# A change to a kernel

A Trainium2 kernel in raw Bass. Each change is traced through the code before it is run; then its result is given, and at the end why.

## The inputs

From the reference program:

~~~python
kernel_name = 'mk_macaron_d1_jaxref_r8_9f1245'
~~~

The reference program's inputs, by name, type and shape:

~~~text
L0_attn_hidden_states: float32 [16, 256, 128]
L0_attn_rel_pos: float32 [1]
L0_attn_Wq: float32 [128, 128]
L0_attn_Wk: float32 [128, 128]
L0_attn_Wv: float32 [128, 128]
L0_attn_Wo: float32 [128, 128]
L0_ffn_router_w: float32 [128, 8]
L0_ffn_router_b: float32 [8]
L0_ffn_W1: float32 [8, 128, 512]
L0_ffn_b1: float32 [8, 512]
L0_ffn_W2: float32 [8, 512, 128]
L0_ffn_b2: float32 [8, 128]
~~~

## The kernel

This version passes the check below. Parts that the changes do not touch are left out, as marked.

~~~python
from contextlib import ExitStack
import concourse.bass as bass
from concourse import mybir
FP32 = mybir.dt.float32
FP32R = mybir.dt.float32r
BF16 = mybir.dt.bfloat16
I32 = mybir.dt.int32
U32 = mybir.dt.uint32
ALU = mybir.AluOpType
ACT = mybir.ActivationFunctionType
AXX = mybir.AxisListType.X
SEQS, SEQ_LEN, D = 16, 256, 128
EXPERTS, FF = 8, 512
HEADS = 8
HEAD_DIM = D // HEADS
EPS = 1e-5
TILE = 128
ROWS = SEQS * SEQ_LEN
ROW_TILES = ROWS // TILE
PAIR = SEQ_LEN // TILE
PAIRS = ROW_TILES // PAIR
TOP_K = 2
PICKS = TOP_K * ROW_TILES
FF_CHUNKS = FF // TILE
SLOT_TILES = PICKS + EXPERTS - 1
EXPERT_STEP = FF + FF_CHUNKS
WEIGHT_LOADS = 2 * EXPERTS + 7
HOT = 8
FAR_BELOW = -3.0e38
AHEAD = 7
NOWHERE = float(1 << 20)
CONST_COLUMNS = {}
# ... lines 33 to 38 left out
CONST_WIDTH = _at
class Step:
    def __init__(self, c, turn=None, unroll=1):
        self.c, self.turn, self.unroll = c, turn, unroll
    @property
    def n(self):
        return self.c if self.turn is None else self.turn * self.unroll + self.c
    def after(self, k):
        return Step(self.c + k, self.turn, self.unroll)
    def within(self, count):
        return self.turn is not None or 0 <= self.c < count
    def slot(self, ring):
        return self.c % ring
    def round(self, ring):
        return self.c // ring if self.turn is None else self.turn * (self.unroll // ring) + self.c // ring
def wait_step(eng, sem, step, per=1):
    if step.turn is None and step.c < 0:
        return
    eng.wait_ge(sem, (step.n + 1) * per)
def wait_slot(eng, sems, step, per=16):
    if step.turn is None and step.c < 0:
        return
    ring = len(sems)
    eng.wait_ge(sems[step.slot(ring)], (step.round(ring) + 1) * per)
def run_steps(eng, count, unroll, lag, lead, body, group=None, tail=0):
    first = unroll + lag
    turns = max(0, (count - lead - tail - first) // unroll)
    for c in range(-lead, first):
        body(Step(c))
    if turns:
        with eng.Fori(0, turns) as turn:
            if group is not None:
                group(Step(first, turn, unroll))
            for c in range(first, first + unroll):
                body(Step(c, turn, unroll))
    for c in range(first + turns * unroll, count + lag):
        body(Step(c))
def build(nc, x_in, router_w, router_b, W1, b1, W2, b2, Wq, Wk, Wv, Wo, consts_in, score_decay_in, out):
    ctx = ExitStack()
    with ctx:
        def sb(name, shape, dt=FP32):
            return ctx.enter_context(nc.sbuf_tensor(name, shape, dt))
        def psum(name, width):
            return ctx.enter_context(nc.psum_tensor(name, [TILE, width], FP32))
        def sem(name):
            return ctx.enter_context(nc.semaphore(name))
        def sems(names, suffix):
            return {n: sem(f"{n}_{suffix}") for n in names.split()}
        def ring(name, count):
            return [sem(f"{name}_{i}") for i in range(count)]
        norm_rows = nc.dram_tensor("norm_rows", (ROWS, D), FP32, kind="Internal").ap()
        pick_rows = nc.dram_tensor("pick_rows", (TOP_K * ROWS, D), FP32, kind="Internal").ap()
        slot_rows = nc.dram_tensor("slot_rows", (SLOT_TILES * TILE, D), FP32, kind="Internal").ap()
# ... lines 92 to 99 left out
        bias_router = sb("bias_router", [TILE, EXPERTS])
        w1 = sb("w1", [D, EXPERTS * EXPERT_STEP])
        w2 = sb("w2", [TILE, EXPERTS * EXPERT_STEP])
        bias2 = sb("bias2", [TILE, EXPERTS * EXPERT_STEP])
        bias1_rows = sb("bias1_rows", [EXPERTS * FF_CHUNKS, TILE])
# ... lines 105 to 118 left out
        def per_expert(name, dt=FP32):
            return sb(name, [TILE, ROW_TILES, EXPERTS], dt)
        best = sb("best", [TILE, TOP_K, ROW_TILES])
        is_best = per_expert("is_best")
        ranked = per_expert("ranked")
# ... lines 124 to 134 left out
        place = per_expert("place")
        place_f = sb("place_f", [TILE, ROW_TILES, TOP_K])
        place_i = sb("place_i", [TILE, PICKS], I32)
        place_part_i = sb("place_part_i", [TILE, 2, PICKS], I32)
# ... lines 139 to 141 left out
        gap_sum = sb("gap_sum", [TILE, ROW_TILES])
        gate = sb("gate", [TILE, TOP_K, ROW_TILES])
        place_high_bf = sb("place_high_bf", [TILE, PICKS], BF16)
        q_or_hot = sb("q_or_hot", [TILE, 2 * HEADS * SEQ_LEN])
# ... lines 146 to 151 left out
        slot_row_f = sb("slot_row_f", [TILE, SLOT_TILES])
        slot_row_sum = sb("slot_row_sum", [TILE, SLOT_TILES])
        slot_row_i = sb("slot_row_i", [TILE, SLOT_TILES], I32)
        spare = sb("spare", [TILE, SLOT_TILES])
        slot_table = sb("slot_table", [TILE, SLOT_TILES + AHEAD, 2], U32)
        past_end = sb("past_end", [TILE, SLOT_TILES, EXPERTS - 1])
        tile_start = sb("tile_start", [TILE, SLOT_TILES])
        tile_expert_f = sb("tile_expert_f", [TILE, SLOT_TILES])
        expert_offset = sb("expert_offset", [TILE, SLOT_TILES], I32)
        row_index = sb("row_index", [TILE, 4 * 2], U32)
        got = sb("got", [TILE, 4, D])
        got_t = sb("got_t", [D, 2, TILE])
        w1_now = sb("w1_now", [D, 2, EXPERT_STEP])
        hidden_t = sb("hidden_t", [TILE, 2, FF])
        result = sb("result", [TILE, 4, D])
        back_index = sb("back_index", [TILE, 2 * PAIR * TOP_K], U32)
        back = sb("back", [TILE, 4, PAIR, TOP_K, D])
        q_blocks = q_or_hot[:, :].rearrange("p (u h i) -> p u h i", u=2, h=HEADS)
        k_t = sb("k_t", [D, 2, SEQ_LEN])
        q_later = sb("q_later", [D, 2, TILE])
        k_first = sb("k_first", [TILE, 2, D])
        V_STEP = TILE + HEAD_DIM
        v_blocks = sb("v_blocks", [TILE, 2, PAIR, HEADS * V_STEP])
        state = sb("state", [D, 2, D])
        weights = sb("weights", [TILE, PAIR, HEADS * TILE])
        o_t = sb("o_t", [D, SEQ_LEN])
        def v_diagonal(u, c):
            return v_blocks[:, u, c, :].rearrange("p (h s) -> p h s", s=V_STEP)[:, :, 0:HEAD_DIM]
        bank01, bank23 = psum("bank01", 1024), psum("bank23", 1024)
        bank4, bank5, bank6, bank7 = (psum(f"bank{i}", 512) for i in range(4, 8))
        ps_scores = [bank01, bank23]
        ps_got_t = [bank01[:, 0:TILE], bank01[:, 512:512 + TILE]]
        ps_hidden_t = [bank4, bank5]
        ps_result = [bank6[:, 0:D], bank7[:, 0:D]]
        consts_loaded, router_loaded, weights_loaded = sem("consts_loaded"), sem("router_loaded"), sem("weights_loaded")
        x_loaded, x_rest_loaded = sem("x_loaded"), sem("x_rest_loaded")
        consts_ready, bias1_ps, bias1_ready = sem("consts_ready"), sem("bias1_ps"), sem("bias1_ready")
        router_zeroed, table_zeroed, v_zeroed = sem("router_zeroed"), sem("table_zeroed"), sem("v_zeroed")
        prep = [sems("stats_done moments_done var_ready inv_ready dev_ready offset_ready norm_ready norm_t_ps "
                     "norm_t_ready "
                     "logits_ps logits_ready", f"prep{f}") for f in range(2)]
        rows_stored = [ring(f"rows_stored_prep{f}", 2) for f in range(2)]
        route = [sems("chain picked ranks_ps gap_ready exp_ready high_ready column_ready base_ready low_ready "
                      "table_ps rows_ready experts_ready", f"route{f}") for f in range(2)]
        expert = [sems("index_copied got_t_ps got_t_ready w1_copied hidden_t_ps hidden_t_ready result_ps "
                       "result_ready", f"ffn{f}") for f in range(2)]
        gathered = [ring(f"gathered_ffn{f}", 4) for f in range(2)]
        result_stored = [ring(f"result_stored_ffn{f}", 4) for f in range(2)]
        back_gathered, back_loaded = ring("back_gathered", 2), ring("back_loaded", 4)
        comb = [sems("index_copied first_added added", f"back{f}") for f in range(2)]
        att = sems("stats_done moments_done var_ready inv_ready dev_ready offset_ready norm_ready norm_t_ps "
                   "norm_t_ready qkv_ps k_ready kv_ready q_later_ready state_ps state_ready scores_ps0 scores_ps1 weights_ready0 "
                   "weights_ready1 o_ps o_ready proj_ps x_ready", "att")
        out_stored = ring("out_stored", 2)
        SCORES_PS = [att["scores_ps0"], att["scores_ps1"]]
        WEIGHTS_READY = [att["weights_ready0"], att["weights_ready1"]]
        def x_pair(step):
            return x[:, bass.ds(step.n * (PAIR * D), PAIR * D)]
        block = ctx.enter_context(nc.Block())
        @block.sync
        def _(sp):
            def rows_of(a, b):
                return x_in[a:b, :, :].rearrange("b (t p) d -> p (b t) d", p=TILE)
            sp.dma_start(x[:, 0:4 * PAIR * D].rearrange("p (t d) -> p t d", d=D), rows_of(0, 4)).then_inc(x_loaded, 16)
            sp.dma_start(x[:, 4 * PAIR * D:].rearrange("p (t d) -> p t d", d=D), rows_of(4, SEQS))\
              .then_inc(x_rest_loaded, 16)
            def store_norm(f, b, which):
                wait_step(sp, prep[f]["norm_ready"], b)
                sp.dma_start(norm_rows.rearrange("(p c) d -> p (c d)", p=TILE)[:, bass.ds(b.n * (PAIR * D), PAIR * D)],
                             norm[:, which, b.slot(2), :]).then_inc(rows_stored[f][b.slot(2)], 16)
            def store_and_load(e):
                b = Step(e.c * 2, e.turn, e.unroll * 2)
                store_norm(0, b, 1)
                sp.dma_start(w1[:, bass.ds(e.n * EXPERT_STEP, FF)], W1[bass.ds(e.n, 1), :, :].rearrange("e p f -> p (e f)"))\
                  .then_inc(weights_loaded, 16)
                store_norm(0, b.after(1), 1)
                sp.dma_start(w2[:, bass.ds(e.n * EXPERT_STEP, FF)].rearrange("p (c d) -> p c d", d=D),
                             W2[bass.ds(e.n, 1), :, :].rearrange("e (c p) d -> p (e c) d", p=TILE))\
                  .then_inc(weights_loaded, 16)
            def store_result(f, j):
                wait_step(sp, expert[f]["result_ready"], j)
                sp.dma_start(slot_rows[bass.ds(j.n * TILE, TILE), :], result[:, j.slot(4), :])\
                  .then_inc(result_stored[f][j.slot(4)], 16)
            def load_back(b):
                wait_step(sp, comb[1]["added"], b.after(-4), PAIR)
                sp.dma_start(back[:, b.slot(4), :, :, :].rearrange("p t k d -> p (t k d)"),
                             pick_rows.rearrange("(p c) d -> p (c d)", p=TILE)
                             [:, bass.ds(b.n * (PAIR * TOP_K * D), PAIR * TOP_K * D)])\
                  .then_inc(back_loaded[b.slot(4)], 16)
            def store_out(b):
                wait_step(sp, comb[1]["added"], b, PAIR)
                sp.dma_start(out[bass.ds(b.n, 1), :, :].rearrange("b (t p) d -> p (b t) d", p=TILE),
                             x_pair(b).rearrange("p (t d) -> p t d", d=D)).then_inc(out_stored[b.slot(2)], 16)
            def last_step(b):
                if b.after(3).within(PAIRS):
                    load_back(b.after(3))
                if b.within(PAIRS):
                    store_out(b)
            run_steps(sp, EXPERTS, 1, 0, 0, store_and_load)
            sp.dma_start(bias1_rows[:, :], b1.rearrange("e (c p) -> (e c) p", p=TILE)).then_inc(weights_loaded, 16)
            sp.dma_start(bias2[:, :].rearrange("p (e f) -> p e f", e=EXPERTS)[:, :, 0:D],
                         b2.rearrange("e d -> (e d)").partition_broadcast(TILE)
                           .rearrange("p (e d) -> p e d", e=EXPERTS)).then_inc(weights_loaded, 16)
            for w, source in ((w_q[:, :], Wq), (w_kv[:, 0:D], Wk), (w_kv[:, D:2 * D], Wv), (w_o[:, :], Wo),
                              (score_decay[:, :], score_decay_in)):
                sp.dma_start(w, source).then_inc(weights_loaded, 16)
            run_steps(sp, SLOT_TILES, 4, 0, 0, lambda j: store_result(0, j))
            run_steps(sp, PAIRS, 2, 0, 0, lambda b: store_norm(1, b, 1))
            for s in range(4):
                sp.wait_ge(result_stored[1][s], len(range(s, SLOT_TILES, 4)) * 16)
            run_steps(sp, PAIRS, 4, 0, 3, last_step)
            for s in range(2):
                sp.wait_ge(out_stored[s], PAIRS // 2 * 16)
        @block.gpsimd
        def _(pool):
            nc.gpsimd.memset(slot_table[:, :, :].rearrange("p j c -> p (j c)"), 0).then_inc(table_zeroed, 1)
            nc.gpsimd.memset(v_blocks[:, :, :, :].rearrange("p a b c -> p (a b c)"), 0.0).then_inc(v_zeroed, 1)
            def copy_row_index(f, j):
                nc.gpsimd.tensor_copy(row_index[:, j.slot(4) * 2:j.slot(4) * 2 + 2],
                                      slot_table[:, bass.ds(j.n, 1), :].rearrange("p a c -> p (a c)"))\
                  .then_inc(expert[f]["index_copied"], 1)
            def gather_tile(f, j):
                n = j.slot(4) * 2
                nc.gpsimd.indirect_dma_start(
                    out=got[:, j.slot(4), :], out_offset=None, in_=norm_rows,
                    in_offset=bass.IndirectOffsetOnAxis(ap=row_index[:, n:n + 1], axis=0))\
                  .then_inc(gathered[f][j.slot(4)], 16)
            def gather_step(j):
                wait_step(pool, expert[0]["index_copied"], j)
                wait_step(pool, expert[0]["got_t_ps"], j.after(-4))
                if j.after(1).within(SLOT_TILES):
                    wait_slot(pool, gathered[0], j.after(1 - 4))
                    copy_row_index(0, j.after(1))
                gather_tile(0, j)
            def gather_scatter_step(j):
                done = j.after(-AHEAD)
                wait_step(pool, expert[1]["index_copied"], j)
                if j.within(SLOT_TILES):
                    wait_step(pool, expert[1]["got_t_ps"], j.after(-4))
                if done.within(SLOT_TILES):
                    wait_step(pool, expert[1]["result_ready"], done)
                if j.after(1).within(SLOT_TILES + AHEAD):
                    if j.after(1 - 4).within(SLOT_TILES):
                        wait_slot(pool, gathered[1], j.after(1 - 4))
                    wait_slot(pool, result_stored[1], done.after(1 - 4))
                    copy_row_index(1, j.after(1))
                if j.within(SLOT_TILES):
                    gather_tile(1, j)
                if done.within(SLOT_TILES):
                    n = j.slot(4) * 2 + 1
                    nc.gpsimd.indirect_dma_start(
                        out=pick_rows, out_offset=bass.IndirectOffsetOnAxis(ap=row_index[:, n:n + 1], axis=0),
                        in_=result[:, done.slot(4), :], in_offset=None, bounds_check=TOP_K * ROWS - 1,
                        oob_is_err=False).then_inc(result_stored[1][done.slot(4)], 16)
            def copy_back_index(b):
                u = b.slot(2)
                nc.gpsimd.tensor_copy(back_index[:, u * 4:u * 4 + 4],
                                      place_i[:, bass.ds(b.n * (PAIR * TOP_K), PAIR * TOP_K)].bitcast(U32))\
                  .then_inc(comb[0]["index_copied"], 1)
            def gather_back(b):
                u = b.slot(2)
                wait_step(pool, comb[0]["index_copied"], b)
                wait_step(pool, comb[0]["added"], b.after(-2), PAIR)
                if b.after(1).within(PAIRS):
                    wait_slot(pool, back_gathered, b.after(1 - 2), 16 * 4)
                    copy_back_index(b.after(1))
                for t in range(PAIR):
                    for k in range(TOP_K):
                        n = u * 4 + t * TOP_K + k
                        nc.gpsimd.indirect_dma_start(
                            out=back[:, u, t, k, :], out_offset=None, in_=slot_rows,
                            in_offset=bass.IndirectOffsetOnAxis(ap=back_index[:, n:n + 1], axis=0))\
                          .then_inc(back_gathered[u], 16)
            def table_and_rows(f):
                pool.wait_ge(route[f]["rows_ready"], 1)
                for s in range(2):
                    pool.wait_ge(rows_stored[f][s], PAIRS // 2 * 16)
            def column_numbers(f):
                def group(g):
                    u = g.slot(2)
                    wait_step(pool, route[f]["high_ready"], g)
                    wait_step(pool, route[f]["table_ps"], g.after(-2))
                    nc.gpsimd.tensor_tensor(high_value[:, u, :, 0, :], high_hot[:, u, :, :],
                                            column_bf[:, bass.ds(g.n * HOT, HOT)].unsqueeze(2)
                                            .to_broadcast([TILE, HOT, SLOT_TILES]), ALU.mult)\
                      .then_inc(route[f]["column_ready"], 1)
                run_steps(pool, PICKS // HOT, 2, 0, 0, group)
            column_numbers(0)
            table_and_rows(0)
            copy_row_index(0, Step(0))
            run_steps(pool, SLOT_TILES, 4, 0, 0, gather_step, tail=1)
            for s in range(4):
                pool.wait_ge(result_stored[0][s], len(range(s, SLOT_TILES, 4)) * 16)
            copy_back_index(Step(0))
            run_steps(pool, PAIRS, 2, 0, 0, gather_back, tail=1)
            column_numbers(1)
            table_and_rows(1)
            copy_row_index(1, Step(0))
            run_steps(pool, SLOT_TILES, 4, 8, 0, lambda j: gather_scatter_step(j)
                      if j.within(SLOT_TILES + AHEAD) else None)
        @block.scalar
        def _(act):
            act.dma_start(consts[:, :], consts_in).then_inc(consts_loaded, 16)
            act.dma_start(w_router[:, 0:EXPERTS], router_w).then_inc(router_loaded, 16)
            act.dma_start(bias_router[:, :], router_b.partition_broadcast(TILE)).then_inc(router_loaded, 16)
            def invert_deviation(s, b, which):
                u = b.slot(2)
                wait_step(act, s["inv_ready"], b)
                nc.scalar.activation(inv_dev[:, which, u, :], inv_var[:, which, u, :], ACT.Sqrt)\
                  .then_inc(s["dev_ready"], 1)
            def normalise(s, b, which, reader, stored=None):
                u = b.slot(2)
                wait_step(act, s["offset_ready"], b)
                wait_step(act, reader, b.after(-2))
                if stored is not None:
                    wait_slot(act, stored, b.after(-2))
                for t in range(PAIR):
                    last = nc.scalar.activation(norm[:, which, u, t * D:(t + 1) * D],
                                                x[:, bass.ds((b.n * PAIR + t) * D, D)], ACT.Identity,
                                                bias=offset_dev[:, which, u, t:t + 1],
                                                scale=inv_dev[:, which, u, t:t + 1])
                last.then_inc(s["norm_ready"], 1)
            def copy_norm_t(s, b, which, ps, readers):
                wait_step(act, s["norm_t_ps"], b)
                wait_step(act, readers, b.after(-2))
                nc.scalar.activation(norm_t[:, which, b.slot(2), :], ps, ACT.Copy)\
                  .then_inc(s["norm_t_ready"], 1)
            def first_prep(b):
                if b.after(1).within(PAIRS):
                    normalise(prep[0], b.after(1), 1, prep[0]["norm_t_ps"], rows_stored[0])
                if b.after(2).within(PAIRS):
                    invert_deviation(prep[0], b.after(2), 1)
                if b.within(PAIRS):
                    copy_norm_t(prep[0], b, 1, (bank6, bank7)[b.slot(2)][:, 0:SEQ_LEN], prep[0]["logits_ps"])
            def exp_gap(f):
                act.wait_ge(route[f]["gap_ready"], 1)
                nc.scalar.activation(gap_exp[:, :], gap[:, :], ACT.Exp).then_inc(route[f]["exp_ready"], 1)
            def pick_bases(f):
                def group(g):
                    u = g.slot(2)
                    wait_step(act, route[f]["high_ready"], g)
                    wait_step(act, route[f]["table_ps"], g.after(-2))
                    nc.scalar.activation(high_value[:, u, :, 1, :], high_hot[:, u, :, :], ACT.Copy,
                                         scale=const["pick_base"]).then_inc(route[f]["base_ready"], 1)
                run_steps(act, PICKS // HOT, 2, 0, 0, group)
            def copy_got_t(f, j):
                wait_step(act, expert[f]["got_t_ps"], j)
                wait_step(act, expert[f]["hidden_t_ps"], j.after(-2))
                nc.scalar.activation(got_t[:, j.slot(2), :], ps_got_t[j.slot(2)], ACT.Copy)\
                  .then_inc(expert[f]["got_t_ready"], 1)
            def relu_tile(f, j):
                u = j.slot(2)
                wait_step(act, expert[f]["hidden_t_ps"], j)
                wait_step(act, expert[f]["result_ps"], j.after(-2))
                for c in range(FF_CHUNKS):
                    last = nc.scalar.activation(hidden_t[:, u, c * TILE:(c + 1) * TILE],
                                                ps_hidden_t[u][:, c * TILE:(c + 1) * TILE], ACT.Relu,
                                                bias=w1_now[:, u, FF + c:FF + c + 1])
                last.then_inc(expert[f]["hidden_t_ready"], 1)
            def expert_step(f, s):
                if s.after(1).within(SLOT_TILES):
                    relu_tile(f, s.after(1))
                if s.after(3).within(SLOT_TILES):
                    copy_got_t(f, s.after(3))
            def copy_queries(b):
                u = b.slot(2)
                wait_step(act, att["qkv_ps"], b)
                wait_step(act, SCORES_PS[1], b.after(-2))
                for h in range(HEADS):
                    nc.scalar.activation(q_blocks[:, u, h, :], bank4[:, 0:SEQ_LEN], ACT.Copy,
                                         scale=const["head_rows"][:, h:h + 1])
                nc.scalar.activation(k_t[:, u, :], bank4[:, SEQ_LEN:2 * SEQ_LEN], ACT.Copy)\
                  .then_inc(att["k_ready"], 1)
            def copy_o(b):
                wait_step(act, att["o_ps"], b)
                wait_step(act, att["proj_ps"], b.after(-1))
                nc.scalar.activation(o_t[:, :], bank7[:, 0:SEQ_LEN], ACT.Copy).then_inc(att["o_ready"], 1)
            def middle(s):
                if s.after(-1).within(PAIRS):
                    invert_deviation(prep[1], s.after(-1), 1)
# ... lines 432 to 453 left out
        def _(dve):
# ... lines 455 to 460 left out
            nc.vector.tensor_copy(before_bf[:, :], const["before"])
# ... lines 462 to 464 left out
            def carry_wait():
                nc.vector.memset(wait_carrier[:, :], 0.0)
# ... lines 467 to 482 left out
            def scale_mean(s, b, which):
                u = b.slot(2)
                wait_step(dve, s["dev_ready"], b)
                wait_step(dve, s["norm_ready"], b.after(-2))
                nc.vector.scalar_tensor_tensor(offset_dev[:, which, u, :], moments[:, which, u, :, 0], -1.0,
                                               inv_dev[:, which, u, :], ALU.mult, ALU.mult)\
                  .then_inc(s["offset_ready"], 1)
            def add_router_bias(s, b, ps):
                wait_step(dve, s["logits_ps"], b)
                nc.vector.tensor_tensor(
                    logits[:, bass.ds(b.n * PAIR, PAIR), :],
                    ps.rearrange("p (t c) -> p t c", t=PAIR)[:, :, 0:EXPERTS],
                    bias_router[:, :].unsqueeze(1).to_broadcast([TILE, PAIR, EXPERTS]), ALU.add)\
                  .then_inc(s["logits_ready"], 1)
            def first_prep(b):
                if b.turn is None and b.c + 2 == 4:
                    dve.wait_ge(x_rest_loaded, 16)
                if b.after(1).within(PAIRS):
                    scale_mean(prep[0], b.after(1), 1)
                if b.after(2).within(PAIRS):
                    take_stats(prep[0], b.after(2), 1)
                if b.after(-1).within(PAIRS):
                    add_router_bias(prep[0], b.after(-1),
                                    (bank6, bank7)[b.after(-1).slot(2)][:, SEQ_LEN:2 * SEQ_LEN])
            def route_rows(f):
                r = route[f]
                done = [0]
                def link(ins):
                    done[0] += 1
                    ins.then_inc(r["chain"], 1)
                    dve.wait_ge(r["chain"], done[0])
                def over_experts(a):
                    return a.unsqueeze(2).to_broadcast([TILE, ROW_TILES, EXPERTS])
# ... lines 516 to 536 left out
                link(nc.vector.tensor_tensor_scan(running[:, :], ones_row[:, :],
                                                  counts[:, :, :].rearrange("p e t -> p (e t)"), 0.0,
                                                  ALU.mult, ALU.add))
                running_e = running[:, :].rearrange("p (e t) -> p e t", e=EXPERTS)
                nc.vector.tensor_copy(total[:, 1:EXPERTS + 1], running_e[:, :, ROW_TILES - 1])
                link(nc.vector.tensor_tensor(counts[:, :, :], running_e, counts[:, :, :], ALU.subtract))
                link(nc.vector.scalar_tensor_tensor(padded_i[:, :], total[:, 1:EXPERTS + 1], float(TILE - 1),
                                                    total[:, 0:EXPERTS], ALU.add, ALU.subtract))
                link(nc.vector.tensor_scalar(padded_i[:, :], padded_i[:, :], -TILE, None, ALU.bitwise_and))
                link(nc.vector.tensor_copy(padded_f[:, :], padded_i[:, :]))
                link(nc.vector.tensor_tensor_scan(ends[:, 1:EXPERTS + 1], ones_row[:, 0:EXPERTS], padded_f[:, :],
                                                  0.0, ALU.mult, ALU.add))
                link(nc.vector.tensor_tensor(shift[:, :], ends[:, 0:EXPERTS], total[:, 0:EXPERTS], ALU.subtract))
                link(nc.vector.tensor_tensor(counts[:, :, :], counts[:, :, :],
                                             shift[:, :].unsqueeze(2).to_broadcast([TILE, EXPERTS, ROW_TILES]),
                                             ALU.add))
                link(nc.vector.tensor_tensor(place[:, :, :],
                                             bank4[:, 0:256].rearrange("p (t e) -> p t e", e=EXPERTS),
                                             counts[:, :, :].rearrange("p e t -> p t e"), ALU.add))
                for k in range(TOP_K):
                    link(nc.vector.tensor_tensor(ranked[:, :, :], pick[k][:, :, :], place[:, :, :], ALU.mult))
                    link(nc.vector.tensor_reduce(place_f[:, :, k], ranked[:, :, :], AXX, ALU.add))
                link(nc.vector.tensor_copy(place_i[:, :], place_f[:, :, :].rearrange("p t k -> p (t k)")))
                nc.vector.tensor_scalar(place_part_i[:, 0, :], place_i[:, :], TILE - 1, None, ALU.bitwise_and)
# ... lines 561 to 564 left out
                def hot_group(g):
                    u = g.slot(2)
                    wait_step(dve, r["table_ps"], g.after(-2))
                    nc.vector.tensor_tensor(high_hot[:, u, :, :],
                                            column_bf[:, 0:SLOT_TILES].unsqueeze(1).to_broadcast([TILE, HOT, SLOT_TILES]),
                                            place_high_bf[:, bass.ds(g.n * HOT, HOT)].unsqueeze(2)
                                            .to_broadcast([TILE, HOT, SLOT_TILES]), ALU.is_equal)\
                      .then_inc(r["high_ready"], 1)
                    for i in range(HOT):
                        last = nc.vector.tensor_scalar(low_hot[:, u, i, :], column_bf[:, :],
                                                       place_low[:, bass.ds(g.n * HOT + i, 1)], None, ALU.is_equal)
                    last.then_inc(r["low_ready"], 1)
                run_steps(dve, PICKS // HOT, 2, 0, 0, hot_group)
                dve.wait_ge(table_zeroed, 1)
                dve.wait_ge(r["table_ps"], PICKS // HOT)
                link(nc.vector.tensor_copy(slot_row_f[:, :], bank5[:, 0:SLOT_TILES]))
                link(nc.vector.tensor_tensor(slot_row_sum[:, :], slot_row_f[:, :],
                                             bank5[:, SLOT_TILES:2 * SLOT_TILES], ALU.add))
                link(nc.vector.tensor_scalar(slot_row_i[:, :], slot_row_sum[:, :], -float(PICKS), 0.0, ALU.add,
                                             ALU.max))
                if f == 1:
                    link(nc.vector.tensor_scalar(spare[:, :], slot_row_sum[:, :], 0.0, NOWHERE, ALU.is_equal,
                                                 ALU.mult))
                    nc.vector.scalar_tensor_tensor(slot_table[:, AHEAD:, 1], slot_row_sum[:, :], -float(PICKS), spare[:, :],
                                                   ALU.add, ALU.add)
                nc.vector.tensor_scalar(slot_table[:, 0:SLOT_TILES, 0].bitcast(I32), slot_row_i[:, :],
                                        TOP_K.bit_length() - 1, None, ALU.logical_shift_right).then_inc(r["rows_ready"], 1)
                link(nc.vector.tensor_tensor(
                    past_end[:, :, :], tile_start[:, :].unsqueeze(2).to_broadcast([TILE, SLOT_TILES, EXPERTS - 1]),
                    ends[:, 1:EXPERTS].unsqueeze(1).to_broadcast([TILE, SLOT_TILES, EXPERTS - 1]), ALU.is_ge))
                link(nc.vector.tensor_reduce(tile_expert_f[:, :], past_end[:, :, :], AXX, ALU.add))
                nc.vector.tensor_scalar(expert_offset[:, :], tile_expert_f[:, :], float(EXPERT_STEP), None, ALU.mult)\
                  .then_inc(r["experts_ready"], 1)
                dve.wait_ge(r["exp_ready"], 1)
                link(nc.vector.tensor_scalar(gap_sum[:, :], gap_exp[:, :], 2.0, 2.0, ALU.mult, ALU.add))
                link(nc.vector.reciprocal(gate[:, 0, :], gap_sum[:, :]))
                link(nc.vector.tensor_tensor(gate[:, 1, :], gate[:, 0, :], gap_exp[:, :], ALU.mult))
            offsets = {}
            def load_offsets(first, count):
                _, values = nc.values_load_multi_w_load_instructions(
                    expert_offset[0:1, bass.ds(first.n, count)], engines=[mybir.EngineType.DVE], min_val=0,
                    max_val=(EXPERTS - 1) * EXPERT_STEP,
                    skip_runtime_bounds_check_because="a sum of EXPERTS - 1 comparisons times EXPERT_STEP")
                for i in range(count):
                    offsets[first.turn is None, first.c + i] = values[i]
            def offset(j):
                key = (j.turn is None, j.c)
                if key not in offsets:
                    load_offsets(j, 1)
                return offsets[key]
            def copy_w1(f, j):
                at = offset(j)
                wait_step(dve, expert[f]["hidden_t_ready"], j.after(-2))
                nc.vector.tensor_copy(w1_now[:, j.slot(2), :], w1[:, bass.ds(at, EXPERT_STEP)])\
                  .then_inc(expert[f]["w1_copied"], 1)
            def add_bias2(f, j):
                at = offset(j)
                wait_step(dve, expert[f]["result_ps"], j)
                wait_slot(dve, result_stored[f], j.after(-4))
                nc.vector.tensor_tensor(result[:, j.slot(4), :], ps_result[j.slot(2)], bias2[:, bass.ds(at, D)],
                                        ALU.add).then_inc(expert[f]["result_ready"], 1)
            def expert_step(f, s):
                if s.within(SLOT_TILES):
                    add_bias2(f, s)
                if s.after(3).within(SLOT_TILES):
                    copy_w1(f, s.after(3))
            def run_experts(f):
                offsets.clear()
                run_steps(dve, SLOT_TILES, 4, 0, 3, lambda s: expert_step(f, s),
                          group=lambda first: load_offsets(first, 7))
            def add_pick(f, k, b):
                u = b.slot(2) if f == 0 else b.slot(4)
                if k:
                    wait_step(dve, comb[f]["first_added"], b, PAIR)
                elif f == 0:
                    wait_slot(dve, back_gathered, b, 16 * 4)
                else:
                    wait_slot(dve, back_loaded, b)
                for t in range(PAIR):
                    row = x[:, bass.ds((b.n * PAIR + t) * D, D)]
                    nc.vector.scalar_tensor_tensor(row, back[:, u, t, k, :],
                                                   gate[:, k, bass.ds(b.n * PAIR + t, 1)], row, ALU.mult, ALU.add)\
                      .then_inc(comb[f]["added" if k else "first_added"], 1)
            def last_adds(s):
                if s.after(1).within(PAIRS):
                    add_pick(1, 0, s.after(1))
                if s.within(PAIRS):
                    add_pick(1, 1, s)
            def weigh_scores(b, c):
                wait_step(dve, SCORES_PS[c], b)
                wait_step(dve, att["o_ps"], b.after(-1))
                nc.vector.tensor_tensor(weights[:, c, :], ps_scores[c][:, :], score_decay[:, :], ALU.mult)\
                  .then_inc(WEIGHTS_READY[c], 1)
            def copy_keys_values(b):
                u = b.slot(2)
                wait_step(dve, att["qkv_ps"], b)
                wait_step(dve, att["o_ps"], b.after(-2))
                nc.vector.tensor_tensor(k_first[:, u, :], bank5[:, 0:D], const["key_decay"], ALU.mult)
                for c in range(PAIR):
                    last = nc.vector.tensor_copy(v_diagonal(u, c), bank5[:, D * (1 + c):D * (2 + c)]
                                                 .rearrange("p (h e) -> p h e", h=HEADS))
                last.then_inc(att["kv_ready"], 1)
            def decay_queries(b):
                wait_step(dve, att["k_ready"], b)
                nc.vector.tensor_tensor(q_later[:, b.slot(2), :], bank4[:, TILE:SEQ_LEN], const["query_decay"],
                                        ALU.mult).then_inc(att["q_later_ready"], 1)
            def mask_state(b):
                wait_step(dve, att["state_ps"], b)
                nc.vector.tensor_tensor(state[:, b.slot(2), :], bank5[:, 3 * D:4 * D], const["same_head"], ALU.mult)\
                  .then_inc(att["state_ready"], 1)
            def add_projection(b):
                wait_step(dve, att["proj_ps"], b)
                nc.vector.tensor_tensor(x_pair(b), x_pair(b), bank7[:, SEQ_LEN:2 * SEQ_LEN], ALU.add)\
                  .then_inc(att["x_ready"], 1)
            def middle(s):
                if s.within(PAIRS):
                    weigh_scores(s, 1)
                if s.after(2).within(PAIRS):
                    add_pick(0, 0, s.after(2))
                    add_pick(0, 1, s.after(2))
                    wait_step(dve, comb[0]["added"], s.after(2), PAIR)
                    take_stats(att, s.after(2), 0)
                if s.after(-1).within(PAIRS):
# ... lines 688 to 701 left out
                    wait_step(dve, att["x_ready"], s)
                    take_stats(prep[1], s, 1)
            dve.wait_ge(x_loaded, 16)
            run_steps(dve, PAIRS, 4, 1, 2, first_prep)
            dve.wait_ge(prep[0]["logits_ready"], PAIRS)
            route_rows(0)
            dve.wait_ge(route[0]["experts_ready"], 1)
            dve.wait_ge(weights_loaded, 16 * WEIGHT_LOADS)
            dve.wait_ge(bias1_ps, 1)
            nc.vector.tensor_copy(w1[:, :].rearrange("p (e f) -> p e f", e=EXPERTS)[:, :, FF:EXPERT_STEP],
                                  bank6[:, 0:EXPERTS * FF_CHUNKS].rearrange("p (e c) -> p e c", e=EXPERTS))\
              .then_inc(bias1_ready, 1)
            dve.wait_ge(bias1_ready, 1)
            dve.wait_ge(v_zeroed, 1)
            run_experts(0)
            run_steps(dve, PAIRS, 2, 2, 2, middle)
            dve.wait_ge(prep[1]["logits_ready"], PAIRS)
            route_rows(1)
            dve.wait_ge(route[1]["experts_ready"], 1)
            run_experts(1)
            run_steps(dve, PAIRS, 4, 0, 1, last_adds)
        @block.tensor
        def _(pe):
            identity = const["identity"]
            def transpose_norm(s, b, which, ps):
                wait_step(pe, s["norm_ready"], b)
                for t in range(PAIR):
                    last = nc.tensor.transpose(ps[:, t * TILE:(t + 1) * TILE],
                                               norm[:, which, b.slot(2), t * D:(t + 1) * D], identity)
                last.then_inc(s["norm_t_ps"], 1)
            def router(s, b, ps):
                wait_step(pe, s["norm_t_ready"], b)
                for t in range(PAIR):
                    last = nc.tensor.matmul(ps[:, t * TILE:(t + 1) * TILE],
                                            norm_t[:, 1, b.slot(2), t * TILE:(t + 1) * TILE], w_router[:, :],
                                            start=True, stop=True)
                last.then_inc(s["logits_ps"], 1)
            def first_prep(s):
                b = s.after(1)
                if b.within(PAIRS):
                    wait_step(pe, prep[0]["logits_ready"], b.after(-2))
                    transpose_norm(prep[0], b, 1, (bank6, bank7)[b.slot(2)][:, 0:SEQ_LEN])
                if s.within(PAIRS):
                    router(prep[0], s, (bank6, bank7)[s.slot(2)][:, SEQ_LEN:2 * SEQ_LEN])
            def route_rows(f):
                r = route[f]
                pe.wait_ge(r["picked"], 1)
                flat = picked_bf[:, :, :].rearrange("p t e -> p (t e)")
                nc.tensor.matmul(bank4[:, 0:256], before_bf[:, :], flat, start=True, stop=True)
                nc.tensor.matmul(bank4[:, 256:512], ones_bf[:, :], flat, start=True, stop=True)\
                  .then_inc(r["ranks_ps"], 1)
                def table_group(g):
                    u = g.slot(2)
                    wait_step(pe, r["low_ready"], g)
                    wait_step(pe, r["column_ready"], g)
                    wait_step(pe, r["base_ready"], g)
                    for i in range(HOT):
                        last = nc.tensor.matmul(bank5[:, 0:2 * SLOT_TILES], low_hot[:, u, i, :],
                                                high_value[:, u, i, :, :],
                                                start=g.turn is None and g.c == 0 and i == 0,
                                                stop=g.turn is None and g.c == PICKS // HOT - 1 and i == HOT - 1)
                    last.then_inc(r["table_ps"], 1)
                run_steps(pe, PICKS // HOT, 2, 0, 0, table_group, tail=2)
            offsets = {}
            def load_offsets(first, count):
                _, values = nc.values_load_multi_w_load_instructions(
                    expert_offset[0:1, bass.ds(first.n, count)], engines=[mybir.EngineType.PE], min_val=0,
                    max_val=(EXPERTS - 1) * EXPERT_STEP,
                    skip_runtime_bounds_check_because="a sum of EXPERTS - 1 comparisons times EXPERT_STEP")
                for i in range(count):
                    offsets[first.turn is None, first.c + i] = values[i]
            def offset(j):
                key = (j.turn is None, j.c)
                if key not in offsets:
                    load_offsets(j, 1)
                return offsets[key]
            def transpose_got(f, j):
                wait_slot(pe, gathered[f], j)
                wait_step(pe, expert[f]["got_t_ready"], j.after(-2))
                nc.tensor.transpose(ps_got_t[j.slot(2)], got[:, j.slot(4), :], identity)\
                  .then_inc(expert[f]["got_t_ps"], 1)
            def first_product(f, j):
                u = j.slot(2)
                wait_step(pe, expert[f]["got_t_ready"], j)
                wait_step(pe, expert[f]["w1_copied"], j)
                wait_step(pe, expert[f]["hidden_t_ready"], j.after(-2))
                for c in range(FF_CHUNKS):
                    last = nc.tensor.matmul(ps_hidden_t[u][:, c * TILE:(c + 1) * TILE],
                                            w1_now[:, u, c * TILE:(c + 1) * TILE], got_t[:, u, :],
                                            start=True, stop=True)
                last.then_inc(expert[f]["hidden_t_ps"], 1)
            def second_product(f, j):
                at, u = offset(j), j.slot(2)
                wait_step(pe, expert[f]["hidden_t_ready"], j)
                wait_step(pe, expert[f]["result_ready"], j.after(-2))
                for c in range(FF_CHUNKS):
                    last = nc.tensor.matmul(ps_result[u], hidden_t[:, u, c * TILE:(c + 1) * TILE],
                                            w2[:, bass.ds(at + c * D, D)], start=c == 0, stop=c == FF_CHUNKS - 1)
                last.then_inc(expert[f]["result_ps"], 1)
            def expert_step(f, s):
                if s.after(1).within(SLOT_TILES):
                    first_product(f, s.after(1))
                if s.within(SLOT_TILES):
                    second_product(f, s)
                if s.after(3).within(SLOT_TILES):
                    transpose_got(f, s.after(3))
            def run_experts(f):
                pe.wait_ge(route[f]["experts_ready"], 1)
                offsets.clear()
                run_steps(pe, SLOT_TILES, 4, 0, 3, lambda s: expert_step(f, s),
                          group=lambda first: load_offsets(first, 4))
            def project(b):
                u = b.slot(2)
                wait_step(pe, att["norm_t_ready"], b)
                wait_step(pe, att["state_ready"], b.after(-1))
                xt = norm_t[:, 0, u, :]
                nc.tensor.matmul(bank4[:, 0:SEQ_LEN], w_q[:, :], xt, start=True, stop=True)
                nc.tensor.matmul(bank4[:, SEQ_LEN:2 * SEQ_LEN], w_kv[:, 0:D], xt, start=True, stop=True)
                nc.tensor.matmul(bank5[:, 0:2 * D], xt[:, 0:TILE], w_kv[:, :], start=True, stop=True)
                nc.tensor.matmul(bank5[:, 2 * D:3 * D], xt[:, TILE:SEQ_LEN], w_kv[:, D:2 * D], start=True, stop=True)\
                  .then_inc(att["qkv_ps"], 1)
            def make_state(b):
                u = b.slot(2)
                wait_step(pe, att["kv_ready"], b)
                nc.tensor.matmul(bank5[:, 3 * D:4 * D], k_first[:, u, :], v_diagonal(u, 0), start=True, stop=True)\
                  .then_inc(att["state_ps"], 1)
            def score(b, c, g):
                u = b.slot(2)
                if g == 0:
                    wait_step(pe, att["k_ready"], b)
                    wait_step(pe, WEIGHTS_READY[c], b.after(-1))
                last = nc.tensor.matmul(ps_scores[c][:, g * 512:(g + 1) * 512],
                                        k_t[:, u, c * TILE:(c + 1) * TILE],
                                        q_blocks[:, u, g * 4:(g + 1) * 4, c * TILE:(c + 1) * TILE],
                                        start=True, stop=True)
                if g == 1:
                    last.then_inc(SCORES_PS[c], 1)
# ... lines 839 to 854 left out
            def project_out(b):
                wait_step(pe, att["o_ready"], b)
                for c in range(PAIR):
                    last = nc.tensor.matmul(bank7[:, SEQ_LEN + c * D:SEQ_LEN + (c + 1) * D],
                                            o_t[:, c * TILE:(c + 1) * TILE], w_o[:, :], start=True, stop=True)
                last.then_inc(att["proj_ps"], 1)
            def middle(s):
                if s.after(1).within(PAIRS):
                    project(s.after(1))
# ... lines 864 to 920 left out
def kernel(L0_attn_hidden_states, L0_attn_rel_pos, L0_attn_Wq, L0_attn_Wk, L0_attn_Wv, L0_attn_Wo,
# ... lines 922 to 934 left out
    ins = [nc.dram_tensor(n, a.shape, mybir.dt.from_np(a.dtype), kind="ExternalInput").ap()
           for n, a in arrays.items()]
    out = nc.dram_tensor("out_rows", (SEQS, SEQ_LEN, D), FP32, kind="ExternalOutput").ap()
# ... lines 938 to 940 left out
~~~

## The check

Each version is built for the chip and then run in the instruction-level simulator with its race detector on. The run must end, and the outputs must be finite and agree with the reference within bounds. A version can fail by a data race, a semaphore race, a deadlock, NaN or inf, wrong values, a read of memory that it has not written, or a refusal by the build. The simulator fills memory that was never written with NaN and refuses most reads of bytes that still belong to an earlier tile.

## Change 1, to the kernel above

~~~diff
--- before.py
+++ after.py
@@ -164,8 +164,13 @@
         w1_now = sb("w1_now", [D, 2, EXPERT_STEP])
         hidden_t = sb("hidden_t", [TILE, 2, FF])
         result = sb("result", [TILE, 4, D])
-        back_index = sb("back_index", [TILE, 2 * PAIR * TOP_K], U32)
+        back_index = sb("back_index", [TILE, 4 * PAIR * TOP_K], U32)
         back = sb("back", [TILE, 4, PAIR, TOP_K, D])
+        def last_back(b, count):
+            width = PAIR * TOP_K * D
+            half = (w1, w2)[b // (PAIRS // 2)]
+            b %= PAIRS // 2
+            return half[:, b * width:(b + count) * width]
         q_blocks = q_or_hot[:, :].rearrange("p (u h i) -> p u h i", u=2, h=HEADS)
         k_t = sb("k_t", [D, 2, SEQ_LEN])
         q_later = sb("q_later", [D, 2, TILE])
@@ -197,12 +202,12 @@
                        "result_ready", f"ffn{f}") for f in range(2)]
         gathered = [ring(f"gathered_ffn{f}", 4) for f in range(2)]
         result_stored = [ring(f"result_stored_ffn{f}", 4) for f in range(2)]
-        back_gathered, back_loaded = ring("back_gathered", 2), ring("back_loaded", 4)
+        back_gathered, back_loaded = ring("back_gathered", 4), ring("back_loaded", PAIRS // 2)
         comb = [sems("index_copied first_added added", f"back{f}") for f in range(2)]
         att = sems("stats_done moments_done var_ready inv_ready dev_ready offset_ready norm_ready norm_t_ps "
                    "norm_t_ready qkv_ps k_ready kv_ready q_later_ready state_ps state_ready scores_ps0 scores_ps1 weights_ready0 "
                    "weights_ready1 o_ps o_ready proj_ps x_ready", "att")
-        out_stored = ring("out_stored", 2)
+        out_stored = sem("out_stored")
         SCORES_PS = [att["scores_ps0"], att["scores_ps1"]]
         WEIGHTS_READY = [att["weights_ready0"], att["weights_ready1"]]
         def x_pair(step):
@@ -232,21 +237,15 @@
                 wait_step(sp, expert[f]["result_ready"], j)
                 sp.dma_start(slot_rows[bass.ds(j.n * TILE, TILE), :], result[:, j.slot(4), :])\
                   .then_inc(result_stored[f][j.slot(4)], 16)
-            def load_back(b):
-                wait_step(sp, comb[1]["added"], b.after(-4), PAIR)
-                sp.dma_start(back[:, b.slot(4), :, :, :].rearrange("p t k d -> p (t k d)"),
-                             pick_rows.rearrange("(p c) d -> p (c d)", p=TILE)
-                             [:, bass.ds(b.n * (PAIR * TOP_K * D), PAIR * TOP_K * D)])\
-                  .then_inc(back_loaded[b.slot(4)], 16)
-            def store_out(b):
-                wait_step(sp, comb[1]["added"], b, PAIR)
-                sp.dma_start(out[bass.ds(b.n, 1), :, :].rearrange("b (t p) d -> p (b t) d", p=TILE),
-                             x_pair(b).rearrange("p (t d) -> p t d", d=D)).then_inc(out_stored[b.slot(2)], 16)
-            def last_step(b):
-                if b.after(3).within(PAIRS):
-                    load_back(b.after(3))
-                if b.within(PAIRS):
-                    store_out(b)
+            def load_back(i):
+                width = 2 * PAIR * TOP_K * D
+                sp.dma_start(last_back(2 * i, 2), pick_rows.rearrange("(p c) d -> p (c d)", p=TILE)
+                             [:, i * width:(i + 1) * width]).then_inc(back_loaded[i], 16)
+            def store_out(i):
+                sp.wait_ge(comb[1]["added"], (2 * i + 2) * PAIR)
+                sp.dma_start(out[2 * i:2 * i + 2, :, :].rearrange("b (t p) d -> p (b t) d", p=TILE),
+                             x[:, 2 * i * PAIR * D:(2 * i + 2) * PAIR * D].rearrange("p (t d) -> p t d", d=D))\
+                  .then_inc(out_stored, 16)
             run_steps(sp, EXPERTS, 1, 0, 0, store_and_load)
             sp.dma_start(bias1_rows[:, :], b1.rearrange("e (c p) -> (e c) p", p=TILE)).then_inc(weights_loaded, 16)
             sp.dma_start(bias2[:, :].rearrange("p (e f) -> p e f", e=EXPERTS)[:, :, 0:D],
@@ -259,9 +258,11 @@
             run_steps(sp, PAIRS, 2, 0, 0, lambda b: store_norm(1, b, 1))
             for s in range(4):
                 sp.wait_ge(result_stored[1][s], len(range(s, SLOT_TILES, 4)) * 16)
-            run_steps(sp, PAIRS, 4, 0, 3, last_step)
-            for s in range(2):
-                sp.wait_ge(out_stored[s], PAIRS // 2 * 16)
+            for i in range(PAIRS // 2):
+                load_back(i)
+            for i in range(PAIRS // 2):
+                store_out(i)
+            sp.wait_ge(out_stored, PAIRS // 2 * 16)
         @block.gpsimd
         def _(pool):
             nc.gpsimd.memset(slot_table[:, :, :].rearrange("p j c -> p (j c)"), 0).then_inc(table_zeroed, 1)
@@ -304,16 +305,16 @@
                         in_=result[:, done.slot(4), :], in_offset=None, bounds_check=TOP_K * ROWS - 1,
                         oob_is_err=False).then_inc(result_stored[1][done.slot(4)], 16)
             def copy_back_index(b):
-                u = b.slot(2)
+                u = b.slot(4)
                 nc.gpsimd.tensor_copy(back_index[:, u * 4:u * 4 + 4],
                                       place_i[:, bass.ds(b.n * (PAIR * TOP_K), PAIR * TOP_K)].bitcast(U32))\
                   .then_inc(comb[0]["index_copied"], 1)
             def gather_back(b):
-                u = b.slot(2)
+                u = b.slot(4)
                 wait_step(pool, comb[0]["index_copied"], b)
-                wait_step(pool, comb[0]["added"], b.after(-2), PAIR)
+                wait_step(pool, comb[0]["added"], b.after(-4), PAIR)
                 if b.after(1).within(PAIRS):
-                    wait_slot(pool, back_gathered, b.after(1 - 2), 16 * 4)
+                    wait_slot(pool, back_gathered, b.after(1 - 4), 16 * 4)
                     copy_back_index(b.after(1))
                 for t in range(PAIR):
                     for k in range(TOP_K):
@@ -343,7 +344,7 @@
             for s in range(4):
                 pool.wait_ge(result_stored[0][s], len(range(s, SLOT_TILES, 4)) * 16)
             copy_back_index(Step(0))
-            run_steps(pool, PAIRS, 2, 0, 0, gather_back, tail=1)
+            run_steps(pool, PAIRS, 4, 0, 0, gather_back, tail=1)
             column_numbers(1)
             table_and_rows(1)
             copy_row_index(1, Step(0))
@@ -633,17 +634,20 @@
                 run_steps(dve, SLOT_TILES, 4, 0, 3, lambda s: expert_step(f, s),
                           group=lambda first: load_offsets(first, 7))
             def add_pick(f, k, b):
-                u = b.slot(2) if f == 0 else b.slot(4)
                 if k:
                     wait_step(dve, comb[f]["first_added"], b, PAIR)
                 elif f == 0:
                     wait_slot(dve, back_gathered, b, 16 * 4)
-                else:
-                    wait_slot(dve, back_loaded, b)
+                elif b.c % 2 == 0:
+                    dve.wait_ge(back_loaded[b.c // 2], 16)
                 for t in range(PAIR):
                     row = x[:, bass.ds((b.n * PAIR + t) * D, D)]
-                    nc.vector.scalar_tensor_tensor(row, back[:, u, t, k, :],
-                                                   gate[:, k, bass.ds(b.n * PAIR + t, 1)], row, ALU.mult, ALU.add)\
+                    if f == 0:
+                        got_back = back[:, b.slot(4), t, k, :]
+                    else:
+                        got_back = last_back(b.c, 1)[:, (t * TOP_K + k) * D:(t * TOP_K + k + 1) * D]
+                    nc.vector.scalar_tensor_tensor(row, got_back, gate[:, k, bass.ds(b.n * PAIR + t, 1)], row,
+                                                   ALU.mult, ALU.add)\
                       .then_inc(comb[f]["added" if k else "first_added"], 1)
             def last_adds(s):
                 if s.after(1).within(PAIRS):
@@ -714,12 +718,13 @@
             dve.wait_ge(bias1_ready, 1)
             dve.wait_ge(v_zeroed, 1)
             run_experts(0)
-            run_steps(dve, PAIRS, 2, 2, 2, middle)
+            run_steps(dve, PAIRS, 4, 2, 2, middle)
             dve.wait_ge(prep[1]["logits_ready"], PAIRS)
             route_rows(1)
             dve.wait_ge(route[1]["experts_ready"], 1)
             run_experts(1)
-            run_steps(dve, PAIRS, 4, 0, 1, last_adds)
+            for b in range(-1, PAIRS):
+                last_adds(Step(b))
         @block.tensor
         def _(pe):
             identity = const["identity"]
~~~

### Trace

1. The diff, hunk by hunk.
 - `back_index` goes from 2 to 4 slots of 4 U32 columns. A helper `last_back` gives views of `w1` and `w2`.
 - `back_gathered` becomes 4 semaphores, `back_loaded` 8, and `out_stored` one.
 - SP: `load_back(i)` moves two pairs into `last_back(2*i, 2)`; `store_out(i)` stores two pairs. `run_steps(... last_step)` becomes two Python loops and one final wait.
 - GpSimd: `copy_back_index` and `gather_back` use `slot(4)` and distances of 4, unrolled by 4.
 - DVE: `add_pick` reads `back` at slot 4 for f=0 and `last_back` for f=1; `middle` is unrolled by 4; `last_adds` is a Python loop.

2. Sizes. `w1` and `w2` are FP32, [128, 8*516] = 4128 columns. `width` in `last_back` is 2*2*128 = 512. For i=0, `last_back(0, 2)` is `w1[:, 0:1024]`. For i=3, b=6 gives `w1[:, 3072:4096]`. For i=4, b=8 selects `w2` and b%8=0, so columns 0:1024. For i=7, b=14 gives `w2[:, 3072:4096]`. 4096 is below 4128, and no two-pair load straddles the halves. Growth in SBUF is 8 U32 columns, 32 bytes a partition, which is small. Semaphores grow by 2+4-1 = 5. The named ones add up to roughly 140, against the 256 given in the Trainium skill's "Architecture — The Big Picture".

3. Is the content placed as it is read? `pick_rows` as `(p c) d -> p (c d)` has 64*128 = 8192 columns. Load i takes columns 1024*i to 1024*(i+1), thus pairs 2i and 2i+1, each 512 columns ordered t, k, d. The reader takes `last_back(b.c, 1)[:, (t * TOP_K + k) * D:...]`. For b=9, t=1, k=0: `w2` columns 512+256 to 512+384. Load 4 put `pick_rows` columns 4096+768 there, and the old form had pair 9 at 9*512 = 4608 plus 256 = 4864. The numbers agree.

4. Are the weights dead when `load_back` overwrites them? This load no longer waits on `added`, so everything rests on `sp.wait_ge(result_stored[1][s], len(range(s, SLOT_TILES, 4)) * 16)`. SLOT_TILES is 64+7 = 71, so slots 0 to 2 wait for 18*16 = 288 and slot 3 for 17*16 = 272. Those are the full counts.
 The scatter of tile j is issued after `wait_step(pool, expert[1]["result_ready"], done)`. `result_ready` follows DVE's wait on `result_ps`, which rides on the last matmul reading `w2[:, bass.ds(at + c * D, D)]`. TensorE matmuls complete in program order, so all w2 reads up to tile 70 are done.
 For w1, `tensor_copy(w1_now..., w1[:, bass.ds(at, EXPERT_STEP)])` increments `w1_copied`; `first_product` waits for it, then `hidden_t_ps`, `hidden_t_ready`, `second_product` and `result_ps` follow. The read of tile 70 therefore precedes `result_ready` 71. Both tensors are closed by the chain.
 First-time writers (weight DMAs, the bias copy into w1) precede these reads through `weights_loaded` and `bias1_ready`.

5. Is `pick_rows` complete at that point? The same four waits need the full increment of every scatter. The Trainium skill's "DMA: Bandwidth & Descriptors" says the data has landed only at the full count, and that is what SP waits for before all eight loads.

6. DVE reading the loads. Loop b=-1: `add_pick(1, 0, Step(0))` waits `back_loaded[0] >= 16`. b=0: `add_pick(1,0,1)`, odd, does not wait, but DVE has already passed the wait for load 0, which covers pair 1; then `add_pick(1,1,0)` waits `first_added >= 2`. b=7: pair 8 waits `back_loaded[4]`. b=14: pair 15 runs under load 7, whose wait came at b=13. b=15: only `add_pick(1,1,15)`. Each `back_loaded` semaphore has one DMA and one threshold, so no other increment can meet it.
 Both uses in `x` are ordered by `first_added`: pair b's second add needs (b+1)*2. Pair 0 with t=1 is the second increment, so both rows are done. The operands are SBUF FP32 with a [128,1] scalar, all starting at partition 0, legal for `scalar_tensor_tensor`.

7. Stores. `store_out(i)` waits `added >= (2*i+2)*2`: i=0 needs 4, which is pairs 0 and 1; i=7 needs 32, all pairs. DVE meanwhile writes later pairs only. The source `x[:, 512*i:512*i+512]` split as (t d) has four tiles; `out[2*i:2*i+2]` gives p (b t) d with b*t = 4, the form the initial x load uses. `out_stored` collects 8*16 = 128, and the only wait is for 128, the complete total, so a partial mixture cannot pass it.

8. The GpSimd ring. `run_steps(pool, 16, 4, 0, 0, ..., tail=1)`: first=4, turns=(16-1-4)//4=2; steps 0..3, then 4..11, then 12..15. Step 3: `added` at -1 returns; `back_gathered` for b=0 waits slot 0 for 64, then the index for pair 4 goes into columns 0:4, last read by gathers of pair 0. Step 4 in the loop: `added` for 0 needs 2, and its four gathers refill `back` slot 0. Step 9 (turn 1, c=5): after(-3) has c=2, slot 2, round 1, so wait 128; that is pair 6, and the index written is pair 10's, slot 2. Step 15 writes no index.
 Can the wait for one round be met by another round? Pair b+4 increments the same semaphore only after `added` of b, which DVE reaches after its own wait for b. Pool's wait at b+3 precedes its own issue of b+4. Four DMAs share one count, but every wait is for all 64.

9. Does anything else live in slots 2 and 3 of `back` during the middle phase? The views in left-out lines 146 to 151 come before `back` is allocated, and no other printed phase-0 line uses slots 2 and 3 of `back`. The old phase-1 loads that used all four slots are gone.

10. DVE `middle`. With lag 2 and lead 2: first=6, turns=(16-2-6)//4=2; steps -2..5, then 6..13, then 14..17. Inside the loop the furthest lookahead is 13+2 = 15, in range. For s.c=9, turn 1: after(2) has c=11, n=15, slot 3, round 1+2=3, so wait 256, matching pair 15 as the fourth use of slot 3. Ring-2 buffers keep parity since 4 is even; counted waits use `n`. Other engines keep unroll 2 in their `middle`, which only alters their own code. Parts of `middle`, `mix_values` and `take_stats` are left out and are not judged.

11. Deadlock? Gather b needs adds of b-4; add b needs gather b; the first four are free. In the last phase, loads need only scatters, adds need loads, and stores need adds: no cycle. `place_i` is rewritten in `route_rows(1)` after DVE waited for gather 15, which was issued after index copy 15 completed.
 More indirect DMAs may be outstanding, up to 16 of 128 rows rather than 8. The Trainium skill warns of descriptor overflow in the carveout without giving a count, so a small risk remains.

12. Weighing. No fault was found. The riskiest new access is the DMA into `w1` and `w2` over live weights; the line that closes it is SP's wait on `result_stored[1][s]` for all 71 tiles. Residual risk sits in the left-out DVE lines and the longer loop body. The forecast is a pass.

Verdict before the run: it passes the check (chance of passing: 88 in 100).

### Result

The version passed the check.

## Why change 1 passed

A near version failed with a data race:

~~~text
RaceCondition: Single-core race (core 0)
READ(back) without proper synchronization with prior op WRITE(back) that updates back_gathered_2 to 144, but this READ only waited on back_gathered_2 >= 128. The prior op is SDMA packets on SWDGE queue 0 (qPoolDynamic) engines 0,1,2,3,4,5,6,7,8,9,10,11,12,13,14,15 (#111 on engine 0).
Prior Instruction I-554 :  PL DMACopy out=[dt.float32@back_set+1024:[[2048, 128], [1, 128]]] in=[dt.float32@slot_rows_set:[[128, 9088], [1, 128]], dt.uint32@back_index_set+8:[[16, 128], [1, 1]], R[Pool_last_index_552]] queue=qPoolDynamic mode=Copy oob_is_err=True cce_op=AluOpType.bypass single_packet=False ant_dge_precooked=False  update:S[back_gathered_2]+=16
[cut]
~~~

From that version to this one:

~~~diff
--- before.py
+++ after.py
@@ -719,5 +719,5 @@
             dve.wait_ge(v_zeroed, 1)
             run_experts(0)
-            run_steps(dve, PAIRS, 2, 2, 2, middle)
+            run_steps(dve, PAIRS, 4, 2, 2, middle)
             dve.wait_ge(prep[1]["logits_ready"], PAIRS)
             route_rows(1)
~~~

The easiest place to break is DVE's wait on the gathers of `back`. `Step.slot(ring)` uses only `c`, and `round` adds `turn * (unroll // ring)`, so a ring of 4 works in a loop only when the unroll is a multiple of 4. This rule comes from the code. The line that keeps it is `run_steps(dve, PAIRS, 4, 2, 2, middle)`: each turn moves four pairs, `c` names the true slot, and the awaited count rises by 64.

The near version differs only in unroll 2. Its loop covers c = 4 and 5, so `s.after(2)` has c = 6 or 7 on every turn. With `2 // 4 == 0`, c = 6 always means slot 2, round 1 and a wait for 128, while the pair number runs 6, 8, 10, 12, 14.

The message fits. `back_gathered_2` reaches 128 with pair 6, and 144 is the first gather of pair 10. Its destination `back_set+1024` is slot 2 (2 × 512 floats), and its index starts at element 8. The READ waited only for 128. The message does not name that instruction; it is likely the f=0 add of a turn after the first.

The loads over `w1` and `w2` are held by SP's full waits on `result_stored[1]`.

The trace in hindsight. The forecast was right. Step 10 decided it: turn 1, c = 11 gives pair 15, slot 3, round 3 and a wait for 256, which recounts correctly and is the count that unroll 2 would miss. Step 8 did the same for GpSimd with 128 at step 9, and step 4's counts of 288 and 272 hold. The trace did not ask what an unroll below the ring size would do.

Step 9 on the unseen views and step 10's "Other engines keep unroll 2" rest on left-out lines. The pass settles the doubts about those lines for the simulator. Step 11's doubt about more outstanding descriptors is answered there too, but not for the chip, where no run is shown.

To carry over. When a ring is enlarged in code whose slot and round come from the loop's constant part, check that every engine that indexes or waits on that ring unrolls by a multiple of the new size, and compute the awaited count for the second loop turn.
